# A change to a kernel

A Trainium2 kernel in raw Bass. Each change is traced through the code before it is run; then its result is given, and at the end why.

## The inputs

From the reference program:

~~~python
kernel_name = 'mk_gps_d2_gnn_r16_65ac3d'
~~~

The reference program's inputs, by name, type and shape:

~~~text
x: float32 [1250, 768]
src: int32 [21250]
dst: int32 [21250]
L0_gnn_W1: float32 [768, 768]
L0_gnn_a_src1: float32 [4, 192]
L0_gnn_a_dst1: float32 [4, 192]
L0_gnn_b1: float32 [768]
L0_gnn_W2: float32 [768, 768]
L0_gnn_a_src2: float32 [4, 192]
L0_gnn_a_dst2: float32 [4, 192]
L0_gnn_b2: float32 [768]
L0_mix_qkv_w: float32 [2304, 768]
L0_mix_qkv_b: float32 [2304]
L0_mix_proj_w: float32 [768, 768]
L0_mix_proj_b: float32 [768]
L0_mix_rf: float32 [256, 96]
L0_ffn_router_w: float32 [4, 768]
L0_ffn_router_b: float32 [4]
L0_ffn_w1: float32 [4, 768, 1536]
L0_ffn_b1: float32 [4, 1536]
L0_ffn_w2: float32 [4, 1536, 768]
L0_ffn_b2: float32 [4, 768]
L0_ffn_ln_g: float32 [768]
L0_ffn_ln_b: float32 [768]
L1_gnn_W1: float32 [768, 768]
L1_gnn_att_src1: float32 [768]
L1_gnn_att_dst1: float32 [768]
L1_gnn_b1: float32 [768]
L1_gnn_W2: float32 [768, 768]
L1_gnn_att_src2: float32 [768]
L1_gnn_att_dst2: float32 [768]
L1_gnn_b2: float32 [768]
L1_mix_Wq: float32 [768, 768]
L1_mix_bq: float32 [768]
L1_mix_Wk: float32 [768, 768]
L1_mix_bk: float32 [768]
L1_mix_Wv: float32 [768, 768]
L1_mix_bv: float32 [768]
L1_mix_Wo: float32 [768, 768]
L1_mix_bo: float32 [768]
L1_ffn_router_w: float32 [8, 768]
L1_ffn_w1: float32 [8, 128, 768]
L1_ffn_w2: float32 [8, 768, 128]
~~~

## The kernel

This version passes the check below. Parts that the changes do not touch are left out, as marked.

~~~python
import concourse.bass as bass
from concourse import mybir
from contextlib import ExitStack
F32 = mybir.dt.float32
BF16 = mybir.dt.bfloat16
U16 = mybir.dt.uint16
I32 = mybir.dt.int32
U32 = mybir.dt.uint32
ALU = mybir.AluOpType
ACT = mybir.ActivationFunctionType
AX = mybir.AxisListType.X
N, D = 1250, 768
T, NT = 125, 10
KD = D // 128
# ... lines 15 to 18 left out
CH = [(0, 500), (500, 500), (1000, 250)]
TG = [(0, 4), (4, 4), (8, 2)]
HALF = D // 2
CNT = N * N + T
NEG_BIG = -1.0e30
LN_EPS = 1e-5
SLOPE = 0.2
H0, C0 = 4, 192
MH, MD, RF = 8, 96, 256
HID, HM = 1536, 12
E1, I1 = 8, 128
VBANKS, ABANKS = 5, 3
def front(layer):
    if layer > 1:
        seq = [("h", (t, 0)) for t in range(NT)] + [("asrow", 0)]
        for t in range(NT):
# ... lines 35 to 46 stand in the diff
def plan():
    V, A = [], []
    def turned(stage, groups=range(3)):
# ... lines 50 to 57 stand in the diff
            if what == "h":
                A.append(("h", layer) + i)
            elif what == "asrow":
                A.extend(("asrow", layer, i, q) for q in range(3))
            elif what == "rows":
                rows(i)
        if heads > 1:
            for h in range(heads - 1):
                rows(h + 1)
            V.extend(("acc", layer, h, b) for h in range(heads) for b in range(5))
# ... lines 68 to 71 left out
    for t in range(NT):
        for half in range(2):
            V.append(("v", t, half))
            for _ in range(2):
                if keys:
                    V.append(keys.pop(0))
    V.extend(keys)
    def qk(h):
        V.extend((x, h, c) for x in "qk" for c in range(3))
    qk(0)
    for h in range(MH):
        A.append(("kn", h))
        A.extend(("qn", h, c) for c in range(3))
        A.extend(("pk", h, i) for i in range(5))
        A.extend(("pq", h, m, c) for m in range(2) for c in range(3))
        V.append(("kv", h))
# ... lines 88 to 98 left out
    V.append(("logits",))
    for u in range(11):
        if u < 10:
            A.extend(("f1", u, i) for i in range(6))
# ... lines 103 to 105 left out
    A.extend(("q1", m, 0) for m in range(KD))
    turned("ln1", (1, 2))
    A.extend(("q1", m, c) for c in (1, 2) for m in range(KD))
# ... lines 109 to 118 left out
    A.extend(("g1", 0, i) for i in range(4))
    turned("lng", (2,))
    V.append(("router",))
    A.extend(("g1", 1, i) for i in range(4))
    V.append(("imp",))
    for c in range(6):
        if 1 < c < 5:
            A.extend(("g1", c, i) for i in range(4))
# ... lines 127 to 130 left out
    return V, A
def gps_kernel(nc, w, out):
    V_LIST, A_LIST = plan()
    V_AT = {name: i for i, name in enumerate(V_LIST)}
    A_AT = {name: i for i, name in enumerate(A_LIST)}
    counts = [nc.dram_tensor(f"count_matrix{i}", [CNT, 1], F32).ap() for i in range(2)]
    ct_dram = nc.dram_tensor("ct_saved", [T, NT * N], U16).ap()
    neg_dram = nc.dram_tensor("neg_saved", [T, NT * N], BF16).ap()
    res = [nc.dram_tensor(f"residual{i}", [N, D], F32).ap() for i in range(5)]
    XMID0, X1, X2, XMID1, X3 = range(5)
    ctx = ExitStack()
    with ctx:
        def sem(name):
            return ctx.enter_context(nc.semaphore(name))
        ARENA = 53200
        arena = ctx.enter_context(nc.sbuf_tensor("arena", [128, ARENA], F32))
# ... lines 147 to 149 left out
        def mem(at, *shape):
            n = 1
            for s in shape:
                n *= s
            assert at + n <= ARENA, (at, shape)
            v = arena[:, at:at + n]
            if len(shape) == 1:
                return v
            names = "abcd"[:len(shape)]
            return v.rearrange(f"p ({' '.join(names)}) -> p {' '.join(names)}",
# ... lines 160 to 166 stand in the diff
        Y = mem(C_AT, NT, D)
        NEG = arena[:, C_AT:C_AT + 6250].bitcast(BF16).rearrange("p (a b) -> p a b", a=NT)
# ... lines 169 to 174 stand in the diff
            n = 1
            for s in shape:
                n *= s
            at = used[0]
            used[0] += n
            assert used[0] <= ROW_AT
            return mem(at, *shape) if shape else None
        IDENT = small(128)
        ONES = small(1)
        STATS = small(2, 2, 6)
        MV = small(NT, 2)
        STD = small(NT)
        RSTD, NMR = small(NT), small(NT)
        VAR = small(NT)
        SC2 = small(2, H0, NT)
        ASC, ADC = SC2[:, 0], SC2[:, 1]
        AS2, MX, EM, P1C, P2C = (small(H0, NT) for _ in range(5))
        RS = small(12)
        RS2 = small(12)
        POOLC = small(KD)
        LG = small(4)
        RB = small(4)
        CMP, CMP2 = small(4, 4), small(4, 4)
        LT4 = small(4, 4)
        IOTA4 = small(4)
        RANK = small(4)
        SEL = small(2, 4)
        TMP4 = small(2, 4)
        IDXF = small(2)
        LV = small(2)
        IDXI = small(2).bitcast(I32)
        GATE = small(2)
        CO = small(16)
        IS = small(2, 4)
# ... lines 209 to 215 stand in the diff
        V0 = mem(B_AT, NT, MH, MD + 1)
        AT = mem(B_AT, KD, N)
        QK_AT = F_AT
        QKW = [mem(QK_AT + i * 1152, 2, KD, MD) for i in range(2)]
        QT, KT, Q2, K2 = (mem(QK_AT + 2304 + i * N, N) for i in range(4))
        PQ = mem(QK_AT + 7304, 2, N)
# ... lines 222 to 224 left out
        def in_d(*shape):
# ... lines 226 to 230 left out
            assert d[0] <= W_AT
# ... lines 232 to 236 left out
        HALVES = in_d(128)
        SRCI, DSTI = in_d(EC).bitcast(I32), in_d(EC).bitcast(I32)
        SRCF, DSTF, KEY, SEEN, COUNT, FIRSTF, IDXE = (in_d(EC) for _ in range(7))
        IDX_I = in_d(EC).bitcast(I32)
        TRASHI, TRASH = in_d(1).bitcast(I32), in_d(1)
        LOWER = in_d(T)
# ... lines 243 to 249 stand in the diff
        ET4 = [mem(F_AT + i * N, N) for i in range(4)]
        ET1 = [mem(F_AT + i * 2500, NT, 250) for i in range(2)]
        E2_AT = F_AT + 5000
        E24 = [mem(E2_AT + i * N, N) for i in range(2)]
        E21 = mem(E2_AT, NT, 250)
        PROW = [[mem(F_AT + 7500 + (2 * s + i) * N, N) for i in range(2)] for s in range(2)]
        ASROW = [mem(F_AT + 12500, N), mem(F_AT + 3750, N)]
        WA_PART = [[mem(F_AT + at + i * n, n) for i in range(2)]
                   for at, n in ((12500, C0), (12500, C0), (9216, D), (10000, D))]
        assert F_AT + 13750 <= K_AT
        CS = [[mem(F_AT + (2 * s + i) * N, N) for i in range(2)] for s in range(2)]
        W1 = mem(D_AT, KD, HID)
        W2 = mem(D_AT + KD * HID, HM, D)
        HB_AT = D_AT + KD * HID + HM * D
# ... lines 264 to 267 left out
        SLOT_F = [mem(B_AT + 6000 + i * D, D) for i in range(2)]
        QT1 = mem(D_AT, KD, N)
        K1 = mem(C_AT, NT, D)
        V1 = mem(B_AT, NT, KD, 129)
        WQ = mem(B_AT, KD, D)
        WF = [mem(F_AT + i * KD * D, KD, D) for i in range(2)]
        TE = [mem(F_AT + 9216 + i * 500, 500) for i in range(2)]
        TR = [mem(F_AT + 10216 + i * 500, 500) for i in range(2)]
        KVB = mem(F_AT + 11216, KD, 130)
        BQ1 = mem(F_AT + 12002, KD)
        NBQ1 = mem(F_AT + 12008, KD)
        SLOT_1 = [mem(F_AT + 12014 + i * D, D) for i in range(2)]
        assert F_AT + 12014 + 2 * D <= K_AT
        GW1 = mem(D_AT, KD, E1 * I1)
        GW2 = mem(D_AT + KD * E1 * I1, E1, D)
        G_AT = D_AT + KD * E1 * I1 + E1 * D
        GA = [mem(G_AT + i * 2000, E1, 250) for i in range(2)]
        SLOT_2 = [mem(G_AT + 4000 + i * D, D) for i in range(2)]
# ... lines 286 to 296 left out
        v_filled, a_filled = sem("v_filled"), sem("a_filled")
        v_drained, a_drained = sem("v_drained"), sem("a_drained")
# ... lines 299 to 319 left out
        gw_loaded = [sem(f"gat_weight_loaded{i}") for i in range(4)]
        grow_loaded = [sem(f"gat_rows_loaded{i}") for i in range(4)]
        as_made, p_made, h_ones = sem("source_scores_made"), sem("target_scores_made"), sem("h_ones_made")
        gatb_loaded = sem("gat1_bias_loaded")
        slopes_made, larger_made = sem("slopes_made"), sem("larger_made")
# ... lines 325 to 341 left out
        dve_step, act_step, pool_step = sem("dve_step"), sem("act_step"), sem("pool_step")
# ... lines 343 to 345 left out
        def _(pe):
            count = {"V": 0, "A": 0}
            def fill(ring, name):
                at, banks, drained = (V_AT, BANKS_V, v_drained) if ring == "V" else (A_AT, BANKS_A, a_drained)
                i = at[name]
                assert i == count[ring], (name, i, count[ring])
                count[ring] += 1
                if i >= len(banks):
                    pe.wait_ge(drained, i - len(banks) + 1)
                return banks[i % len(banks)]
            def mm(o, lhsT, rhs, start, stop, share=False):
                return pe.matmul(o, lhsT, rhs, start=start, stop=stop, skip_group_check=share)
# ... lines 358 to 367 left out
            def turned(stage, g=2):
                pe.wait_ge(a_drained, A_AT[("tr", stage, g, KD - 1)] + 1)
            def natural_product(ring, name, weight, n, xt, blocks=KD, n0=0, tile=0):
                b = fill(ring, name)
                for k in range(blocks):
                    last = mm(b[0:T, 0:n], xt[:, k, tile * T:(tile + 1) * T], weight[:, k, n0:n0 + n],
                              k == 0, k == blocks - 1)
                last.then_inc(v_filled if ring == "V" else a_filled, 1)
# ... lines 376 to 396 left out
                    natural_product("V", ("v", t, half), W, HALF, XT, n0=half * HALF, tile=t)
# ... lines 398 to 413 left out
            for h in range(MH):
                pe.wait_ge(squares_made, 6 * h + 6)
                b = fill("A", ("kn", h))
                for t in range(NT):
                    last = mm(b[0:T, t:t + 1], K2[0:MD, t * T:(t + 1) * T], HALVES[0:MD, 0:1], True, True)
                last.then_inc(a_filled, 1)
                for c, (n0, n) in enumerate(CH):
                    b = fill("A", ("qn", h, c))
                    mm(b[0:MD + 1, 0:n], HALVES[0:MD, 0:MD + 1], Q2[0:MD, n0:n0 + n], True, True).then_inc(a_filled, 1)
                pe.wait_ge(v_drained, V_AT[("k", h, 2)] + 1)
                for i in range(5):
                    b = fill("A", ("pk", h, i))
                    for j in range(2):
                        t = 2 * i + j
                        last = mm(b[0:T, j * RF:(j + 1) * RF], KT[0:MD, t * T:(t + 1) * T], RFT[0:MD, :], True, True)
                    last.then_inc(a_filled, 1)
                pe.wait_ge(a_drained, A_AT[("qn", h, 2)] + 1)
                for m in range(2):
                    for c, (n0, n) in enumerate(CH):
                        b = fill("A", ("pq", h, m, c))
                        mm(b[:, 0:n], RFT[0:MD + 1, m * 128:(m + 1) * 128], QT[0:MD + 1, n0:n0 + n],
                           True, True).then_inc(a_filled, 1)
                pe.wait_ge(a_drained, A_AT[("pk", h, 4)] + 1)
                pe.wait_ge(v_ones, 1)
                pe.wait_ge(v_drained, V_AT[("v", NT - 1, 1)] + 1)
                b = fill("V", ("kv", h))
                for m in range(2):
                    for t in range(NT):
                        last = mm(b[:, m * 97:(m + 1) * 97], PK[0:T, t, m * 128:(m + 1) * 128], V0[0:T, t, h, :],
# ... lines 443 to 446 left out
                pe.wait_ge(a_drained, A_AT[("pq", h, 1, 2)] + 1)
                pe.wait_ge(v_drained, V_AT[("kv", h)] + 1)
                for i in range(2):
                    b = fill("V", ("num", h, i))
                    for j in range(5):
                        t = 5 * i + j
                        for m in range(2):
                            last = mm(b[0:T, j * 97:(j + 1) * 97], PQ[:, m, t * T:(t + 1) * T], KV0[:, m, :],
# ... lines 455 to 460 left out
            for j in range(NT):
                for half in range(2):
                    natural_product("V", ("proj", j, half), W, HALF, AT, n0=half * HALF, tile=j)
                pe.wait_ge(count_summed, j + 1)
                for g, (t0, n) in enumerate(TG):
                    b = fill("V", ("mask", j, g))
# ... lines 467 to 470 left out
            def column_rows(name, col):
                for q, (t0, n) in enumerate(TG):
                    b = fill("A", name + (q,))
                    for i in range(n):
                        last = pe.transpose(b[:, i * T:(i + 1) * T], col[0:T, t0 + i:t0 + i + 1].to_broadcast([T, 128]),
                                            IDENT[0:T, 0:T])
# ... lines 477 to 491 stand in the diff
                        pe.wait_ge(as_made, layer + 1)
# ... lines 493 to 505 stand in the diff
                pe.wait_ge(a_drained, A_AT[("h", layer, NT - 1, 1)] + 1)
                for h in range(H0):
                    banks = [None] * 5
                    for j in range(NT):
                        n = (layer * H0 + h) * NT + j
                        pe.wait_ge(et_made, n + 1)
                        for t in range(NT):
                            if j == 0 and t % 2 == 0:
                                banks[t // 2] = fill("V", ("acc", layer, h, t // 2))
                            o = banks[t // 2][0:T, (t % 2) * (C0 + 1):(t % 2 + 1) * (C0 + 1)]
                            last = mm(o, ET4[n % 4][0:T, t * T:(t + 1) * T], HN4[0:T, j, h, :],
                                      j == 0 and t % 2 == 0, j == NT - 1, share=True)
                            if j == NT - 1 and t % 2 == 1:
                                last.then_inc(v_filled, 1)
                        if j < NT - 1:
                            last.then_inc(et_used, 1)
# ... lines 522 to 527 stand in the diff
                gat_front(layer)
                pe.wait_ge(a_drained, A_AT[("h", layer, NT - 1, 1)] + 1)
                for g in range(5):
                    pe.wait_ge(et_made, 80 + (layer - 2) * 5 + g + 1)
                    for tt in range(2):
                        for p in range(2):
                            b = fill("V", ("acc", layer, g, 2 * tt + p))
                            n = HALF + p
                            for j in range(NT):
                                last = mm(b[0:T, 0:n], ET1[g % 2][0:T, j, tt * T:(tt + 1) * T],
                                          HN1[0:T, j, p * HALF:p * HALF + n], j == 0, j == NT - 1)
                            last.then_inc(v_filled, 1)
            gat4(0)
            pe.wait_ge(v_drained, V_AT[("acc", 0, H0 - 1, 4)] + 1)
# ... lines 542 to 547 left out
            b = fill("V", ("logits",))
            for k in range(KD):
                last = mm(b[:, 0:4], POOLC[:, k:k + 1].to_broadcast([128, 128]), RW0[:, k, :], k == 0, k == KD - 1)
            last.then_inc(v_filled, 1)
            for u in range(11):
                if u < 10:
                    e, c = divmod(u, 5)
                    for i in range(6):
                        if c == 0:
                            pe.wait_ge(f1_first[i] if e == 0 else f1_loaded[e], 16)
                        b = fill("A", ("f1", u, i))
                        for j in range(2):
                            m = 2 * i + j
                            for k in range(KD):
                                last = mm(b[:, j * 250:(j + 1) * 250], W1[:, k, m * 128:(m + 1) * 128],
                                          XT[:, k, c * 250:(c + 1) * 250], k == 0, k == KD - 1)
                        last.then_inc(a_filled, 1)
                if u > 0:
# ... lines 566 to 568 left out
                    for i in range(4):
                        tt, half = divmod(i, 2)
                        b = fill("V", ("f2", u - 1, i))
                        for m in range(HM):
                            last = mm(b[0:T, 0:HALF], HB[(u - 1) % 2][:, m, tt * T:(tt + 1) * T],
                                      W2[:, m, half * HALF:(half + 1) * HALF], m == 0, m == HM - 1)
                        last.then_inc(v_filled, 1)
            def q1(c):
                n0, n = CH[c]
                for m in range(KD):
                    b = fill("A", ("q1", m, c))
                    for k in range(KD):
                        last = mm(b[:, 0:n], WQ[:, k, m * 128:(m + 1) * 128], XT[:, k, n0:n0 + n], k == 0, k == KD - 1)
# ... lines 582 to 591 left out
            for t in range(NT):
                for half in range(2):
                    natural_product("V", ("k1", t, half), WF[1], HALF, XT, n0=half * HALF, tile=t)
# ... lines 595 to 597 left out
                    natural_product("V", ("v1", t, half), WF[0], HALF, XT, n0=half * HALF, tile=t)
# ... lines 599 to 622 left out
                    natural_product("V", ("proj1", t, half), WF[1], HALF, AT, n0=half * HALF, tile=t)
# ... lines 624 to 680 left out
        def _(act):
            count = [0]
            own = [0]
            def bank(name):
                i = A_AT[name]
                assert i == count[0], (name, i, count[0])
                count[0] += 1
                return BANKS_A[i % ABANKS]
            def turn(stage, into, bias=None, groups=range(3)):
                for g in groups:
                    t0, n = TG[g]
                    for k in range(KD):
                        act.wait_ge(a_filled, A_AT[("tr", stage, g, k)] + 1)
                        b = bank(("tr", stage, g, k))
                        o, i = into[:, k, t0 * T:(t0 + n) * T], b[:, 0:n * T]
                        if bias is None:
                            act.activation(o, i, ACT.Copy).then_inc(a_drained, 1)
                        else:
                            act.activation(o, i, ACT.Relu, bias=bias[:, k:k + 1]).then_inc(a_drained, 1)
# ... lines 700 to 718 left out
            def squares(h):
                for i, x in enumerate("qk"):
                    for c, (n0, n) in enumerate(CH):
                        act.wait_ge(v_drained, V_AT[(x, h, c)] + 1)
                        src, dst = ((QT, Q2), (KT, K2))[i]
                        act.activation(dst[0:MD, n0:n0 + n], src[0:MD, n0:n0 + n], ACT.Square).then_inc(squares_made, 1)
            squares(0)
            for h in range(MH):
                act.wait_ge(a_filled, A_AT[("kn", h)] + 1)
                b = bank(("kn", h))
                act.activation(KN[0:T, :], b[0:T, 0:NT], ACT.Copy).then_inc(a_drained, 1)
                for c, (n0, n) in enumerate(CH):
                    act.wait_ge(a_filled, A_AT[("qn", h, c)] + 1)
                    b = bank(("qn", h, c))
                    act.activation(QT[MD:MD + 1, n0:n0 + n], b[MD:MD + 1, 0:n], ACT.Copy).then_inc(a_drained, 1)
                act.wait_ge(a_drained, A_AT[("kn", h)] + 1)
                for i in range(5):
                    act.wait_ge(a_filled, A_AT[("pk", h, i)] + 1)
                    b = bank(("pk", h, i))
# ... lines 738 to 740 left out
                    last.then_inc(a_drained, 1)
                for m in range(2):
                    for c, (n0, n) in enumerate(CH):
                        act.wait_ge(a_filled, A_AT[("pq", h, m, c)] + 1)
                        b = bank(("pq", h, m, c))
                        act.activation(PQ[:, m, n0:n0 + n], b[:, 0:n], ACT.Exp).then_inc(a_drained, 1)
# ... lines 747 to 749 left out
            def rows(layer, h, parts=range(2)):
                for i in parts:
                    for q, (t0, n) in enumerate(TG):
                        act.wait_ge(a_filled, A_AT[("p", layer, h, i, q)] + 1)
                        b = bank(("p", layer, h, i, q))
                        act.activation(PROW[h % 2][i][:, t0 * T:(t0 + n) * T], b[:, 0:n * T],
                                       ACT.Copy).then_inc(a_drained, 1)
            def step4(layer, i):
                h, j = divmod(i, NT)
                n = layer * H0 * NT + i
                act.wait_ge(a_drained, A_AT[("p", layer, h, 1, 2)] + 1)
                m = n - 4
                if m >= 0:
                    ml, mh, mj = m // (H0 * NT), m // NT % H0, m % NT
                    if mj < NT - 1:
                        act.wait_ge(et_used, (ml * H0 + mh) * (NT - 1) + mj + 1)
                    else:
                        act.wait_ge(v_filled, V_AT[("acc", ml, mh, 4)] + 1)
                act.activation(ET4[n % 4][0:T, :], PROW[h % 2][0][0:T, :], ACT.Exp, bias=ASC[0:T, h, j:j + 1])
                if n >= 2:
                    act.wait_ge(larger_made, n - 1)
                act.activation(E24[n % 2][0:T, :], PROW[h % 2][1][0:T, :], ACT.Exp,
                               bias=AS2[0:T, h, j:j + 1]).then_inc(slopes_made, 1)
                if j in (7, 9) and h + 1 < H0:
                    rows(layer, h + 1, [j // 8])
            def step1(layer, i):
                n = 80 + (layer - 2) * 5 + i
                act.wait_ge(a_drained, A_AT[("p", layer, 0, 1, 2)] + 1)
# ... lines 778 to 780 left out
                for j in range(NT):
                    act.activation(ET1[i % 2][0:T, j, :], PROW[0][0][0:T, cols], ACT.Exp, bias=ASC[0:T, 0, j:j + 1])
# ... lines 783 to 786 left out
            def gat(layer):
                heads = H0 if layer < 2 else 1
                step = step4 if layer < 2 else step1
# ... lines 790 to 792 left out
                        act.wait_ge(slot_stored[k], 240)
                done = 0
                for what, i in front(layer):
                    if what == "h":
                        t, half = i
                        act.wait_ge(a_filled, A_AT[("h", layer, t, half)] + 1)
# ... lines 799 to 805 stand in the diff
                            if half == 0:
                                act.activation(SC2[0:T, :, 0, t], b[0:T, 0:2], ACT.Copy)
                                v = b[0:T, 2:HALF + 2]
                        act.activation(o, v, ACT.Copy).then_inc(a_drained, 1)
                    elif what == "asrow":
                        if i > 1:
                            act.wait_ge(max_done, layer * H0 + i - 1)
                        for q, (t0, n) in enumerate(TG):
                            act.wait_ge(a_filled, A_AT[("asrow", layer, i, q)] + 1)
                            b = bank(("asrow", layer, i, q))
                            act.activation(ASROW[i % 2][:, t0 * T:(t0 + n) * T], b[:, 0:n * T],
                                           ACT.Copy).then_inc(a_drained, 1)
                    elif what == "rows":
                        rows(layer, i)
                    else:
                        step(layer, i)
                        done = i + 1
                for i in range(done, H0 * NT if layer < 2 else 5):
                    step(layer, i)
# ... lines 825 to 832 left out
            turn("gat0", XT, BC[0])
# ... lines 834 to 837 left out
            turn("lnf", XT, groups=(0,))
            deviation(1, 2)
            normalise(1, 2)
            turn("lnf", XT, groups=(1, 2))
            act.wait_ge(routed, 1)
            act.activation(GATE[:, 1:2], LV[:, 1:2], ACT.Exp).then_inc(gate_exp, 1)
            for u in range(10):
# ... lines 845 to 849 left out
                for i in range(6):
                    act.wait_ge(a_filled, A_AT[("f1", u, i)] + 1)
                    b = bank(("f1", u, i))
# ... lines 853 to 856 left out
                    last.then_inc(a_drained, 1)
# ... lines 858 to 867 left out
            turn("ln1", XT, groups=(0,))
            pair_deviation(8)
            act.wait_ge(m1_small, 64)
            act.activation(NBQ1, BQ1, ACT.Copy, scale=-1.0).then_inc(act_step, 1)
            own[0] += 1
            act.wait_ge(act_step, own[0])
            n_te = 0
            for c, (n0, n) in enumerate(CH):
                if c == 1:
                    turn("ln1", XT, groups=(1, 2))
                for m in range(KD):
                    if (c, m) == (0, 2):
                        pair_deviation(9)
                    act.wait_ge(a_filled, A_AT[("q1", m, c)] + 1)
# ... lines 882 to 887 left out
                    act.activation(TR[n_te % 2][:, 0:n], b[:, 0:n], ACT.Relu, bias=BQ1[:, m:m + 1]).then_inc(a_drained, 1)
                    act.wait_ge(act_step, own[0])
                    act.activation(e, e, ACT.Exp, scale=-1.0).then_inc(te_made, 1)
                    n_te += 1
            for t in range(NT):
                for half in range(2):
# ... lines 894 to 896 left out
                    act.activation(e, K1[0:T, t, half * HALF:(half + 1) * HALF], ACT.Relu, scale=-1.0).then_inc(act_step, 1)
                    own[0] += 1
                    act.wait_ge(act_step, own[0])
# ... lines 900 to 910 left out
            def up1(c):
                for i in range(4):
                    act.wait_ge(a_filled, A_AT[("g1", c, i)] + 1)
                    b = bank(("g1", c, i))
                    act.activation(GA[c % 2][:, 2 * i:2 * i + 2, :], b[:, 0:500].rearrange("p (a b) -> p a b", a=2),
                                           ACT.Silu).then_inc(a_drained, 1)
# ... lines 917 to 924 left out
        def _(dve):
            count = [0]
            own = [0]
            def bank(name):
                i = V_AT[name]
                assert i == count[0], (name, i, count[0])
                count[0] += 1
                return BANKS_V[i % VBANKS]
            def step(ins):
                ins.then_inc(dve_step, 1)
                own[0] += 1
                return own[0]
            def after(n):
                if n > 0:
                    dve.wait_ge(dve_step, n)
            def now(ins):
                after(step(ins))
# ... lines 942 to 980 left out
            dve.scalar_tensor_tensor(KEY[0:T], SRCF[0:T], float(N), DSTF[0:T], ALU.mult, ALU.add).then_inc(keys_made, 1)
# ... lines 982 to 985 left out
            def key_group():
# ... lines 987 to 989 left out
                for j in range(min(KEYG, EC - i * KEYG)):
                    c = i * KEYG + j
                    row = b[0:T, j * T:(j + 1) * T]
                    after(scratch[c % 2])
                    step(dve.tensor_scalar(EQ[c % 2][0:T], row, KEY[0:T, c:c + 1], 0.0, ALU.is_equal, ALU.add,
                                           accum_out=COUNT[0:T, c:c + 1]))
                    ins = dve.scalar_tensor_tensor(EQL[c % 2][0:T], row, KEY[0:T, c:c + 1], LOWER[0:T], ALU.is_equal,
                                                   ALU.mult, accum_out=SEEN[0:T, c:c + 1])
                    if j < KEYG - 1 and c < EC - 1:
                        scratch[c % 2] = step(ins)
                    else:
                        ins.then_inc(v_drained, 1)
                        dve.wait_ge(v_drained, V_AT[("key", i)] + 1)
                        scratch[c % 2] = own[0]
                if i % 5 == 4 or i == NKEY - 1:
# ... lines 1005 to 1007 left out
                    step(dve.tensor_scalar(s(FIRSTF), s(SEEN), 1.0, None, ALU.min))
# ... lines 1009 to 1013 left out
            for t in range(NT):
                for half in range(2):
                    dve.wait_ge(v_filled, V_AT[("v", t, half)] + 1)
                    b = bank(("v", t, half))
                    dve.tensor_tensor(V0[0:T, t, 4 * half:4 * half + 4, 0:MD],
                                              b[0:T, 0:HALF].rearrange("p (a b) -> p a b", a=4),
                                              ROW[0][0:T, half * HALF:(half + 1) * HALF].rearrange("p (a b) -> p a b", a=4),
# ... lines 1021 to 1026 left out
            def qk(h):
                for i, x in enumerate("qk"):
                    for c, (n0, n) in enumerate(CH):
                        dve.wait_ge(v_filled, V_AT[(x, h, c)] + 1)
                        b = bank((x, h, c))
                        dve.tensor_scalar((QT, KT)[i][0:MD, n0:n0 + n], b[0:MD, 0:n], QKB[0:MD, i, h:h + 1],
                                                  float(MD) ** -0.5, ALU.add, ALU.mult).then_inc(v_drained, 1)
            qk(0)
            for h in range(MH):
                dve.wait_ge(v_filled, V_AT[("kv", h)] + 1)
                b = bank(("kv", h))
# ... lines 1038 to 1040 left out
                for i in range(2):
                    dve.wait_ge(v_filled, V_AT[("num", h, i)] + 1)
                    b = bank(("num", h, i))
# ... lines 1044 to 1048 left out
                                              r.unsqueeze(2).to_broadcast([T, 5, MD]), ALU.mult).then_inc(v_drained, 1)
            slots_used = [0]
            def slot(slots):
                n = slots_used[0]
                slots_used[0] += 1
                dve.wait_ge(slot_loaded[n % 2], 16 * (n // 2 + 1))
                return slots[n % 2][0:T]
# ... lines 1056 to 1062 stand in the diff
                for k in blocks:
                    for h in range(heads):
                        for i, row in enumerate((a_s, a_d)):
                            cols = slice(h * width, (h + 1) * width)
# ... lines 1067 to 1073 stand in the diff
                                tok[i] = step(ins)
            tok = [0, 0]
            def project(name, slots, bias, between, before=lambda t: None):
                for t in range(NT):
                    before(t)
                    s = slot(slots)
                    now(dve.tensor_tensor(s, s, bias[0:T], ALU.add))
                    for half in range(2):
                        dve.wait_ge(v_filled, V_AT[(name, t, half)] + 1)
                        b = bank((name, t, half))
                        o = s[:, half * HALF:(half + 1) * HALF]
                        dve.tensor_tensor(o, b[0:T, 0:HALF], o, ALU.add).then_inc(v_drained, 1)
                    dve.wait_ge(v_drained, count[0])
# ... lines 1087 to 1094 left out
            def mask(j):
                dve.wait_ge(count_summed, j + 1)
                step(dve.tensor_copy(CT[0:T, j, :], CS[j % 2][0][0:T]))
                for g, (t0, n) in enumerate(TG):
                    dve.wait_ge(v_filled, V_AT[("mask", j, g)] + 1)
                    b = bank(("mask", j, g))
                    dve.tensor_scalar(NEG[0:T, t0:t0 + n, j * T:(j + 1) * T],
# ... lines 1102 to 1104 left out
                    score_weights(0, [j - 3])
            dve.wait_ge(gatb_loaded, 16)
            now(dve.tensor_tensor(ROW[1][0:T], ROW[1][0:T], ROW[5][0:T], ALU.add))
            project("proj", SLOT_M, ROW[1], mask, count_sum)
            after(own[0])
            for k in range(2):
                dve.wait_ge(slot_stored[k], 80)
# ... lines 1112 to 1126 stand in the diff
                    dve.wait_ge(a_drained, A_AT[("asrow", layer, h, 2)] + 1)
                    for t in range(NT):
                        if layer > 0 and h == 0 and t % 2 == 0:
                            dve.wait_ge(neg_loaded[t // 2], 16 * layer)
                        after(tok[n % 2])
                        ins = dve.tensor_tensor_reduce(E24[n % 2][0:T, :], NEG[0:T, t, :], ASROW[h % 2][0:T, :], 1.0, -3e38,
                                                       ALU.add, ALU.max, MX[0:T, h, t:t + 1])
                        if t < NT - 1:
                            tok[n % 2] = step(ins)
                        else:
                            ins.then_inc(max_done, 1)
                            heads_done[0] += 1
# ... lines 1139 to 1150 stand in the diff
                dve.wait_ge(mask_saved, 32)
                def drain_head(h):
                    for k in range(5):
                        dve.wait_ge(v_filled, V_AT[("acc", layer, h, k)] + 1)
                        b = bank(("acc", layer, h, k))
                        v = b[0:T, 0:2 * (C0 + 1)].rearrange("p (a b) -> p a b", a=2)
# ... lines 1157 to 1165 left out
                        for i in range(2):
# ... lines 1167 to 1169 left out
                            if i == 0:
                                step(last)
                        last.then_inc(v_drained, 1)
                        if h < H0 - 1:
                            continue
                        dve.wait_ge(v_drained, count[0])
                        after(own[0])
                        if h == H0 - 1:
                            for i in range(2):
                                step(dve.bn_stats(STATS4[0:T, 2 * k + i, h, :], Y[0:T, 2 * k + i, cols]))
                            after(own[0])
                            for i in range(2):
                                t = 2 * k + i
                                step(dve.bn_aggr(MV[0:T, t, :], STATS4[0:T, t].rearrange("p a b -> p (a b)")))
# ... lines 1184 to 1187 left out
                    if layer == 1 and h == H0 - 1:
                        scale(1, 2)
                for i in range(H0 * NT):
                    n = layer * H0 * NT + i
# ... lines 1192 to 1194 left out
                    dve.tensor_tensor(et, et, E24[n % 2][0:T], ALU.max).then_inc(larger_made, 1)
# ... lines 1196 to 1199 left out
                    if layer == 1 and h > 0 and 3 <= j < 8:
                        dve.wait_ge(v_drained, V_AT[("acc", layer, h - 1, 4)] + 1)
                        after(own[0])
                        for t in (2 * j - 6, 2 * j - 5):
                            step(dve.bn_stats(STATS4[0:T, t, h - 1, :], Y[0:T, t, (h - 1) * C0:h * C0]))
                    if layer == 0 and 13 <= i < 13 + KD:
                        score_weights(1, [i - 13])
                drain_head(H0 - 1)
            def gat1(layer):
# ... lines 1209 to 1212 left out
                def drain_group(g):
                    for tt in range(2):
# ... lines 1215 to 1221 left out
                        for p, b in enumerate((b0, b1)):
                            o = Y[0:T, t, p * HALF:(p + 1) * HALF]
                            if layer == 2:
                                dve.tensor_scalar(o, b[0:T, 0:HALF], r, None, ALU.mult).then_inc(v_drained, 1)
                                continue
                            dve.wait_ge(y_loaded[g], 32)
                            dve.scalar_tensor_tensor(o, b[0:T, 0:HALF], r, o, ALU.mult, ALU.add).then_inc(v_drained, 1)
                        if layer == 3:
                            dve.wait_ge(v_drained, count[0])
# ... lines 1231 to 1255 left out
            for g, (n0, n) in enumerate(CH):
                dve.wait_ge(a_drained, A_AT[("tr", "lnf", g, KD - 1)] + 1)
# ... lines 1258 to 1260 left out
            dve.tensor_scalar(POOLC[:, :], POOLC[:, :], 1.0 / N, None, ALU.mult).then_inc(pooled, 1)
# ... lines 1262 to 1265 left out
            dve.wait_ge(v_drained, count[0])
# ... lines 1267 to 1283 left out
            dve.tensor_tensor(LV[:, 1:2], LV[:, 1:2], LV[:, 0:1], ALU.subtract).then_inc(routed, 1)
# ... lines 1285 to 1296 left out
            def clamp(u, i):
                dve.wait_ge(a_drained, A_AT[("f1", u, i)] + 1)
                s = slice(2 * i, 2 * i + 2)
                dve.tensor_scalar(TB[:, s, :], HB[u % 2][:, s, :], 30.0, None, ALU.min).then_inc(clamped, 1)
            def ratio(u, i):
# ... lines 1302 to 1307 left out
                ins = dve.tensor_tensor(t_, t_, x, ALU.mult)
                if i == 5:
                    ins.then_inc(t_made, 1)
# ... lines 1311 to 1317 left out
            def pair_output(c):
                dve.wait_ge(v_drained, count[0])
# ... lines 1320 to 1357 left out
            for u in range(11):
# ... lines 1359 to 1374 left out
                if u > 0:
                    e, c = divmod(u - 1, 5)
                    for i in range(4):
# ... lines 1378 to 1381 left out
                        dve.scalar_tensor_tensor(o, b[0:T, 0:HALF], GATE[0:T, e:e + 1], o, ALU.mult, ALU.add).then_inc(v_drained, 1)
# ... lines 1383 to 1396 left out
            for t in range(NT):
                for half in range(2):
# ... lines 1399 to 1401 left out
                    dve.tensor_tensor(K1[0:T, t, cols], b[0:T, 0:HALF], ROW[2][0:T, cols], ALU.add).then_inc(v_drained, 1)
                    dve.wait_ge(v_drained, count[0])
# ... lines 1404 to 1454 left out
            dve.tensor_tensor(PR[0:T], v, wide(RMX), ALU.subtract).then_inc(v_drained, 1)
            dve.wait_ge(v_drained, count[0])
# ... lines 1457 to 1475 left out
            dve.wait_ge(v_drained, count[0])
# ... lines 1477 to 1481 left out
            for c in range(6):
                if c < 5:
                    for i in range(4):
                        dve.wait_ge(a_drained, A_AT[("g1", c, i)] + 1)
# ... lines 1486 to 1489 left out
                if c > 0:
                    for i in range(4):
# ... lines 1492 to 1497 left out
                        dve.tensor_tensor(o, b[0:T, 0:HALF], o, ALU.add).then_inc(v_drained, 1)
                        if half == 1:
                            dve.wait_ge(v_drained, count[0])
# ... lines 1501 to 1503 left out
        def _(pool):
            made = [0]
            def const(ins):
                ins.then_inc(consts_made, 1)
# ... lines 1508 to 1539 left out
            pool.wait_ge(a_filled, A_AT[("q1", KD - 1, 2)] + 1)
# ... lines 1541 to 1545 left out
            pool.memset(HN1[0:T, :, D:D + 1], 1.0).then_inc(h_ones, 1)
# ... lines 1547 to 1552 left out
        def _(sp):
            def load(o, i, s):
                sp.dma_start(o, i).then_inc(s, 16)
            def row_load(k, name, s):
                load(ROW[k], w[name].to_broadcast([128, D]), s)
            def vf(name):
                sp.wait_ge(v_filled, V_AT[name] + 1)
            def af(name):
                sp.wait_ge(a_filled, A_AT[name] + 1)
# ... lines 1562 to 1566 left out
            load(W, w["mix0_wv"], wv_loaded)
# ... lines 1568 to 1574 left out
            for k in range(2):
                load(counts[k][0:N * N, :].rearrange("(p c n) o -> p c (n o)", p=T, c=NT),
                     ZERO[0:T].unsqueeze(1).to_broadcast([T, NT, N]), zeros_written)
                load(counts[k][N * N:CNT, :], ZERO[0:T, 0:1], zeros_written)
# ... lines 1579 to 1585 left out
            load(W, w["mix0_wp"], wp_loaded)
# ... lines 1587 to 1591 left out
            def residual(n_pass, src, slots, dst, beside=lambda t: None, reused=lambda t: None):
                def get(t):
                    n = n_pass * NT + t
                    load(slots[n % 2][0:T], src[t * T:(t + 1) * T, :], slot_loaded[n % 2])
                get(0)
                get(1)
                beside(0)
                beside(1)
                for t in range(NT):
# ... lines 1601 to 1605 left out
                    if t + 2 < NT:
                        sp.wait_ge(slot_stored[n % 2], stores[n % 2])
                        reused(t)
                        get(t + 2)
                        beside(t + 2)
                for k in range(2):
                    sp.wait_ge(slot_stored[k], stores[k])
            def tiles_load(src):
                for i in range(5):
                    load(Y[0:T, 2 * i:2 * i + 2, :], src[250 * i:250 * (i + 1), :].rearrange("(a p) d -> p a d", a=2),
                         y_loaded[i])
            def tiles_store(dst, i):
# ... lines 1618 to 1624 stand in the diff
                if j >= 2:
                    vf(("mask", j - 2, 2))
                    sp.wait_ge(v_drained, V_AT[("mask", j - 2, 0)] + 1)
                if j < NT:
                    for k in range(2):
# ... lines 1630 to 1636 stand in the diff
            load(ct_dram, CT[0:T].rearrange("p a b -> p (a b)"), mask_saved)
            load(neg_dram, NEG[0:T].rearrange("p a b -> p (a b)"), mask_saved)
            sp.wait_ge(mask_saved, 32)
            def mask_load(stage, pieces=range(5)):
                for i in pieces:
                    if i % 2 == 0:
                        af(("tr", stage, i // 2, KD - 1))
                    load(NEG[0:T, 2 * i:2 * i + 2, :].rearrange("p a b -> p (a b)"), neg_dram[:, 2 * i * N:(2 * i + 2) * N],
# ... lines 1645 to 1649 left out
            sp.wait_ge(max_done, 2 * H0)
            tiles_load(res[XMID0])
            for i in range(5):
                sp.wait_ge(v_drained, V_AT[("acc", 1, H0 - 1, i)] + 1)
# ... lines 1654 to 1660 left out
            for s in range(2):
                load(ROW[2 + s], w["ffn0_b2"][bass.DynSlice(chosen[s], 1), :].to_broadcast([128, D]), frow_loaded)
# ... lines 1663 to 1688 left out
            load(WS[:, :, 2:], w["gat2_w"], gw_loaded[2])
# ... lines 1690 to 1693 left out
            residual(2, res[X2], SLOT_1, res[XMID1],
                     lambda t: mask_load("mix1", {0: (0, 1), 7: (2, 3), 9: (4,)}.get(t, ())))
# ... lines 1696 to 1698 left out
            load(WS[:, :, 2:], w["gat3_w"], gw_loaded[3])
            mask_load("gat1")
            sp.wait_ge(max_done, 2 * H0 + 2)
# ... lines 1702 to 1743 left out
    for i, (layer, n) in enumerate(((0, 1), (0, 2), (1, 1), (1, 2))):
# ... lines 1745 to 1764 left out
~~~

## The check

Each version is built for the chip and then run in the instruction-level simulator with its race detector on. The run must end, and the outputs must be finite and agree with the reference within bounds. A version can fail by a data race, a semaphore race, a deadlock, NaN or inf, wrong values, a read of memory that it has not written, or a refusal by the build. The simulator fills memory that was never written with NaN and refuses most reads of bytes that still belong to an earlier tile.

## Change 1, to the kernel above

~~~diff
--- before.py
+++ after.py
@@ -35,12 +35,12 @@
             seq.append(("h", (t, 1)))
             seq += {3: [("rows", 0), ("step", 0)], 7: [("step", 1)]}.get(t, [])
         return seq
-    seq = [("asrow", 0), ("asrow", 1)]
+    seq = [("h", (t, 0)) for t in range(NT)] + [("asrow", 0), ("asrow", 1)]
     for t in range(NT):
-        seq += [("h", (t, 0)), ("h", (t, 1))]
-        seq += {2: [("asrow", 2)], 4: [("asrow", 3)]}.get(t, [])
+        seq.append(("h", (t, 1)))
+        seq += {3: [("asrow", 2)], 7: [("asrow", 3)]}.get(t, [])
         if layer == 1:
-            seq += {7: [("rows", 0), ("step", 0)], 8: [("step", 1)], 9: [("step", 2)]}.get(t, [])
+            seq += {5: [("rows", 0), ("step", 0)], 8: [("step", 1)]}.get(t, [])
     if layer == 0:
         seq.append(("rows", 0))
     return seq
@@ -50,8 +50,6 @@
         A.extend(("tr", stage, g, k) for g in groups for k in range(KD))
     def gat(layer):
         heads = H0 if layer < 2 else 1
-        if layer < 2:
-            V.append(("sc", layer))
         def rows(h):
             A.extend(("p", layer, h, i, q) for i in range(2) for q in range(3))
         for what, i in front(layer):
@@ -160,7 +158,7 @@
                                **{k: s for k, s in zip(names[1:], shape[1:])})
         XT_AT, B_AT, C_AT, D_AT = 0, 7500, 15260, 22940
         W_AT = D_AT + 6250
-        F_AT = W_AT + KD * (D + 2)
+        F_AT = W_AT + KD * (D + 8)
         ROW_AT = ARENA - 6 * D
         K_AT = ROW_AT - 838
         XT = mem(XT_AT, KD, N)
@@ -169,6 +167,7 @@
         CT = arena[:, D_AT:D_AT + 6250].bitcast(U16).rearrange("p (a b) -> p a b", a=NT)
         W = mem(W_AT, KD, D)
         WS = mem(W_AT, KD, D + 2)
+        WS8 = mem(W_AT, KD, D + 8)
         ROW = [mem(ROW_AT + i * D, D) for i in range(6)]
         used = [K_AT]
         def small(*shape):
@@ -209,7 +208,6 @@
         B1C = small(2, HM)
         RW0 = small(KD, 4)
         RZ2 = small(2, 3, 2)
-        WA = small(KD, 2, H0)
         BC = [small(KD) for _ in range(2)]
         POOL3 = small(KD, 3)
         STATS4 = ROW[5][:, 0:NT * H0 * 6].rearrange("p (a b c) -> p a b c", a=NT, b=H0)
@@ -243,7 +241,7 @@
         EQ = [in_d(T) for _ in range(2)]
         EQL = [in_d(T) for _ in range(2)]
         SLOT_M = [mem(F_AT + 5000 + i * D, D) for i in range(2)]
-        WG0 = mem(F_AT + 7500, KD, D)
+        WG0 = mem(F_AT + 7500, KD, D + 8)
         ZERO = in_d(N)
         HN4 = mem(B_AT, NT, H0, C0 + 1)
         HN1 = mem(B_AT, NT, D + 1)
@@ -477,15 +475,9 @@
                     last.then_inc(a_filled, 1)
             def gat_front(layer):
                 heads = H0 if layer < 2 else 1
-                weight = (WG0, W, WS, WS)[layer]
+                weight = (WG0, WS8, WS, WS)[layer]
+                scores = 2 * heads
                 pe.wait_ge(wa_made, layer + 1)
-                if layer < 2:
-                    b = fill("V", ("sc", layer))
-                    for t in range(NT):
-                        for k in range(KD):
-                            last = mm(b[0:T, t * 2 * heads:(t + 1) * 2 * heads], XT[:, k, t * T:(t + 1) * T],
-                                      WA[:, k, :, 0:heads], k == 0, k == KD - 1)
-                    last.then_inc(v_filled, 1)
                 pe.wait_ge(h_ones, 1 + layer // 2)
                 for what, i in front(layer):
                     if what == "asrow":
@@ -493,13 +485,9 @@
                         column_rows(("asrow", layer, i), ASC[:, i, :])
                     elif what == "h":
                         t, half = i
-                        if layer < 2:
-                            natural_product("A", ("h", layer) + i, weight, HALF, XT, n0=half * HALF, tile=t)
-                        else:
-                            natural_product("A", ("h", layer) + i, weight, HALF + 2 - 2 * half, XT,
-                                            n0=half * (HALF + 2), tile=t)
+                        natural_product("A", ("h", layer) + i, weight, HALF + scores * (1 - half), XT,
+                                        n0=half * (HALF + scores), tile=t)
                     elif what == "rows":
-                        pe.wait_ge(p_made, layer + 1)
                         rows(layer, i)
             def gat4(layer):
                 gat_front(layer)
@@ -522,6 +510,7 @@
                         if j in (3, 5) and h + 1 < H0:
                             rows(layer, h + 1, [j // 4])
             def rows(layer, h, parts=range(2)):
+                pe.wait_ge(p_made, (0, H0, 2 * H0, 2 * H0 + 1)[layer] + h + 1)
                 for i in parts:
                     column_rows(("p", layer, h, i), (P1C, P2C)[i][:, h, :])
             def gat1(layer):
@@ -799,7 +788,12 @@
                         b = bank(("h", layer, t, half))
                         if heads > 1:
                             o = HN4[0:T, t, 2 * half:2 * half + 2, 0:C0]
-                            v = b[0:T, 0:HALF].rearrange("p (a b) -> p a b", a=2)
+                            v = b[0:T, 0:HALF]
+                            if half == 0:
+                                act.activation(SC2[0:T, :, :, t], b[0:T, 0:2 * H0].rearrange("p (a h) -> p a h", a=2),
+                                               ACT.Copy)
+                                v = b[0:T, 2 * H0:HALF + 2 * H0]
+                            v = v.rearrange("p (a b) -> p a b", a=2)
                         else:
                             o = HN1[0:T, t, half * HALF:(half + 1) * HALF]
                             v = b[0:T, 0:HALF]
@@ -1056,7 +1050,8 @@
             def score_weights(layer, blocks):
                 heads = H0 if layer < 2 else 1
                 a_s, a_d = (ROW[2], ROW[3], ROW[0], ROW[1], ROW[0], ROW[4], ROW[1], ROW[2])[2 * layer:2 * layer + 2]
-                weight = (WG0, W, WS[:, :, 2:], WS[:, :, 2:])[layer]
+                scores = (WG0, WS8, WS, WS)[layer]
+                weight = scores[:, :, 2 * heads:]
                 width = D // heads
                 dve.wait_ge(grow_loaded[layer], 32 if layer == 1 else 48)
                 dve.wait_ge(gw_loaded[layer], 16)
@@ -1067,7 +1062,7 @@
                             after(tok[i])
                             ins = dve.tensor_tensor_reduce(WA_PART[layer][i], weight[:, k, cols], row[:, cols], 1.0, 0.0,
                                                            ALU.mult, ALU.add,
-                                                           WA[:, k, i, h:h + 1] if layer < 2 else WS[:, k, i:i + 1])
+                                                           scores[:, k, i * heads + h:i * heads + h + 1])
                             if (k, h, i) == (KD - 1, heads - 1, 1):
                                 ins.then_inc(wa_made, 1)
                             else:
@@ -1112,15 +1107,7 @@
             def gat_front(layer):
                 heads = H0 if layer < 2 else 1
                 hs = slice(0, heads)
-                if layer < 2:
-                    dve.wait_ge(v_filled, V_AT[("sc", layer)] + 1)
-                    b = bank(("sc", layer))
-                    v = b[0:T, 0:2 * heads * NT].rearrange("p (t a h) -> p a h t", t=NT, a=2)
-                    step(dve.tensor_copy(ADC[0:T, hs], v[:, 1]))
-                    dve.tensor_copy(ASC[0:T, hs], v[:, 0]).then_inc(v_drained, 1)
-                    dve.wait_ge(v_drained, count[0])
-                else:
-                    dve.wait_ge(a_drained, A_AT[("h", layer, NT - 1, 0)] + 1)
+                dve.wait_ge(a_drained, A_AT[("h", layer, NT - 1, 0)] + 1)
                 dve.tensor_scalar(AS2[0:T, hs], ASC[0:T, hs], SLOPE, None, ALU.mult).then_inc(as_made, 1)
                 n = 0
                 for h in range(heads):
@@ -1139,12 +1126,11 @@
                             dve.wait_ge(max_done, heads_done[0])
                             tok[n % 2] = own[0]
                         n += 1
-                after(own[0])
-                now(dve.tensor_tensor(EM[0:T, hs], ADC[0:T, hs], MX[0:T, hs], ALU.add))
-                now(dve.scalar_tensor_tensor(EM[0:T, hs], EM[0:T, hs], SLOPE, EM[0:T, hs], ALU.mult, ALU.max))
-                now(dve.tensor_tensor(P1C[0:T, hs], ADC[0:T, hs], EM[0:T, hs], ALU.subtract))
-                dve.scalar_tensor_tensor(P2C[0:T, hs], ADC[0:T, hs], SLOPE, EM[0:T, hs], ALU.mult,
-                                         ALU.subtract).then_inc(p_made, 1)
+                    now(dve.tensor_tensor(EM[0:T, h], ADC[0:T, h], MX[0:T, h], ALU.add))
+                    now(dve.scalar_tensor_tensor(EM[0:T, h], EM[0:T, h], SLOPE, EM[0:T, h], ALU.mult, ALU.max))
+                    now(dve.tensor_tensor(P1C[0:T, h], ADC[0:T, h], EM[0:T, h], ALU.subtract))
+                    dve.scalar_tensor_tensor(P2C[0:T, h], ADC[0:T, h], SLOPE, EM[0:T, h], ALU.mult,
+                                             ALU.subtract).then_inc(p_made, 1)
             heads_done = [0]
             def gat4(layer):
                 gat_front(layer)
@@ -1618,7 +1604,7 @@
                 load(dst[250 * i:250 * (i + 1), :].rearrange("(a p) d -> p a d", a=2), Y[0:T, 2 * i:2 * i + 2, :],
                      y_stored[i])
             vf(("num", MH - 1, 1))
-            load(WG0, w["gat0_w"], gw_loaded[0])
+            load(WG0[:, :, 8:], w["gat0_w"], gw_loaded[0])
             for k in range(2):
                 sp.wait_ge(added[k], 16 * (EC // 2))
             def count_load(j):
@@ -1630,7 +1616,7 @@
                         load(CS[j % 2][k][0:T], counts[k][j * T * N:(j + 1) * T * N, :].rearrange("(p n) o -> p (n o)", p=T),
                              count_loaded[j % 2])
             residual(0, x, SLOT_M, res[XMID0], count_load)
-            load(W, w["gat1_w"], gw_loaded[1])
+            load(WS8[:, :, 8:], w["gat1_w"], gw_loaded[1])
             row_load(0, "gat1_as", grow_loaded[1])
             row_load(1, "gat1_ad", grow_loaded[1])
             sp.wait_ge(v_drained, V_AT[("mask", NT - 1, 2)] + 1)
~~~

### Trace

1. The hunks in order.
- `front`: layers 0 and 1 emit ten `("h", (t, 0))`, then asrow 0 and 1, then the second halves with asrow 2 at t=3 and asrow 3 at t=7. Layer 1 gets rows 0 and step 0 at t=5 and step 1 at t=8.
- `plan`: ring V loses `("sc", layer)`.
- Layout: `F_AT` moves by 36 words, `WS8` is added, `WA` is removed, and `WG0` widens to D+8.
- PE `gat_front`: the score matmuls go, and h half 0 takes 384+2·heads columns. The `p_made` wait moves into `rows`, per head.
- ACT: an extra copy fills `SC2` from half 0.
- DVE `score_weights`: writes into the weight's leading columns.
- DVE `gat_front`: waits on `a_drained`. The EM/P1C/P2C block moves inside the head loop, with one `p_made` per head.
- SP: loads gat0 and gat1 weights into columns 8 onward.

2. Space. `F_AT` = 29190 + 6·776 = 33846. `ROW_AT` = 53200 − 4608 = 48592 and `K_AT` = 47754. `F_AT + 13750` = 47596, below `K_AT` by 158 words. `SLOT_1` ends at F_AT+13550. `WG0` covers F_AT+7500 to F_AT+12156, and `WA_PART[0]` begins at F_AT+12500. `WS8` ends exactly at `F_AT`. Everything fits.

3. PSUM width and shapes. Half 0 uses n = 392 and half 1 n = 384 starting at column 392, so the weight ends at 776. 392 fp32 are within the 512 of a bank. The score copy goes from [T,2,4] to `SC2[0:T, :, :, t]`, also [T,2,4]. The order i·heads+h in `scores[:, k, i * heads + h...]` matches `"p (a h) -> p a h"`. For layers 2 and 3 it reduces to column i, as before.

4. Who writes the score columns before PE reads them? DVE writes them, and the last write increments `wa_made`, which PE awaits. The first writes come after `gw_loaded[layer]`. For layer 0 that load follows `vf(("num", MH - 1, 1))`, so PE is finished with `PQ`, which lies under `WG0`. For layer 1 the load follows the residual pass, whose stores need the projections that read `W`. The old bytes are free.

5. Does `PROW[0]` (F_AT+7500) overwrite `WG0` too early? In layer 0 rows 0 is last in `front`. ACT copies only after `a_filled` for p, and PE matmuls complete in program order after the h products. Closed.

6. Ring order and deadlock. Plan, PE and ACT all walk `front`, so their indices agree. PE reaches asrow 0 after all first halves, and DVE makes `AS2` after `A_AT[("h", layer, NT-1, 0)]` drains. Asrow 2 on ACT needs `max_done` for head 0, which needs only asrow 0. The `p_made` targets are h+1, 4+h+1, 9 and 10, and DVE makes 4+4+1+1. In layer 1, step 0 (n=40) needs `et_used` ≥ 3·9+7 = 34 and `larger_made` ≥ 39, both met by layer 0. No cycle appears.

7. What did the old `p_made` wait protect? One increment per layer came after all four heads' maxima. So `rows(layer, 0)`, and through it `step4(layer, 0)`, ran only after every `tensor_tensor_reduce` of the front. Those instructions write the full elementwise sum to `E24[n % 2][0:T, :]` as scratch. `step4` on ACT writes the same `E24[n % 2]` (from F_AT+5000) with its Exp. Is that order still present?

8. Layer 0 by hand. DVE finishes head 0 and head 1 and raises `p_made` to 2. ACT passes asrow 2 on `max_done` ≥ 1 and asrow 3 on `max_done` ≥ 2. PE's rows 0 waits only for `p_made` ≥ 1. ACT then drains p for head 0 and enters step 0, n=0:
- `act.wait_ge(a_drained, A_AT[("p", layer, 0, 1, 2)] + 1)` is met;
- m = −4, so there is no `et_used` wait;
- n < 2, so there is no `larger_made` wait;
- it writes `E24[0]`, and step 1 writes `E24[1]`.

DVE's heads 2 and 3 make 20 reductions, ten into each of `E24[0]` and `E24[1]`. ACT has seen at most that head 1 is done. Head 3 waits for asrow 3's drain, which precedes step 0 on ACT and so orders nothing against the later Exp. Neither side waits for the other.

9. Layer 1. ACT reaches step 0 at t=5, before asrow 3 is issued. Only `max_done` ≥ 5 (head 0) is proved. Head 3 must wait for asrow 3, later in ACT's order, so its scratch sums land after step 0's Exp in `E24[0]`. DVE's later `tensor_tensor(et, et, E24[n % 2][0:T], ALU.max)` would then use an overwritten buffer. Values would be wrong too, but the unordered pair comes first, in layer 0.

10. Could `ET4[3]` collide with `ASROW[1]`, both at F_AT+3750? Step 3 follows step 2, which waits `larger_made` ≥ n−1, and DVE makes that only after its whole front. That pair is ordered; steps 0 and 1 have no such wait for `E24`.

11. The removed `after(own[0])`: EM for head h reads `MX` at t=8, whose `dve_step` is not awaited. The last reduction's `max_done` is awaited on the same FIFO queue, and it was issued later. The Trainium skill's VectorE page says a same-engine read after write needs a semaphore. Whether the later instruction's increment covers the earlier write is left open; the verdict does not need it.

12. Layers 2 and 3 have one head, so `p_made` still follows every reduction there.

13. Left-out ACT lines 790 to 792 precede the front loop and lines 825 to 832 follow the steps; the path between asrow 3 and step 0 is printed. The skill's overview says engines are independent and unsynchronised access to one memory is a hazard. The first fault expected is ACT's `E24` writes in layer 0, steps 0 and 1, against DVE's scratch writes for heads 2 and 3. It is unordered on every schedule, so the race detector should report it before any wrong value is compared.

Verdict before the run: it fails with a data race (chance of passing: 4 in 100).

### Result

The version failed with a data race.

~~~text
RaceCondition: Single-core race (core 0)
WRITE(arena) without proper synchronization with prior op WRITE(arena) which is DVE instruction #835, but this WRITE is only synchronized with DVE instructions through #802.
Prior Instruction I-11344 : DVE TENSOR_TENSOR_REDUCE_ADD_MAX wait:S[dve_step]>=516 out=[dt.float32@arena_set+38846:[[53200, 125], [1, 1250]], dt.float32@arena_set+48119:[[53200, 125], [1, 1]]] in=[dt.bfloat16@arena_set+33020:[[106400, 125], [1, 1250]], dt.float32@arena_set+37596:[[53200, 125], [1, 1250]], -300000000000000000000000000000000000000, 1] isa_opcode=174 verify=True op_name=TENSOR_TENSOR_REDUCE_ADD_MAX rd1_en=True subdim=0 shape=CustomDveShape.TTSS imm2=0.0 row=2 perf_max=0 stateful=False 
Current Instruction I-8143 : ACT Activation out=[dt.float32@arena_set+38846:[[53200, 125], [1, 1250]]] in=[dt.float32@arena_set+42596:[[53200, 125], [1, 1250]], dt.float32@arena_set+48047:[[53200, 125], [1, 1]], 1, 0] func=ActivationFunctionType.Exp  update:S[slopes_made]++1
~~~

## Trying a fix

Steps 7 to 9 found this fault. Column 38846 is F_AT+5000, `E24[0]`. DVE's `TENSOR_TENSOR_REDUCE_ADD_MAX` #835 writes it; its second output 48119 is `MX` for head 3, t=2. ACT's Exp in layer 0, step 0, is synchronised only through #802. `step4` needs a wait on all four maxima; layer 1 must issue asrow 3 first.

~~~diff
--- before.py
+++ after.py
@@ -41,5 +41,5 @@
         seq += {3: [("asrow", 2)], 7: [("asrow", 3)]}.get(t, [])
         if layer == 1:
-            seq += {5: [("rows", 0), ("step", 0)], 8: [("step", 1)]}.get(t, [])
+            seq += {5: [("rows", 0)], 8: [("step", 0)], 9: [("step", 1)]}.get(t, [])
     if layer == 0:
         seq.append(("rows", 0))
@@ -756,4 +756,6 @@
                         act.wait_ge(v_filled, V_AT[("acc", ml, mh, 4)] + 1)
                 act.activation(ET4[n % 4][0:T, :], PROW[h % 2][0][0:T, :], ACT.Exp, bias=ASC[0:T, h, j:j + 1])
+                if i == 0:
+                    act.wait_ge(max_done, (layer + 1) * H0)
                 if n >= 2:
                     act.wait_ge(larger_made, n - 1)
~~~

`max_done` at 4 and 8 orders step 0's second Exp and everything later on ACT behind all scratch sums of that layer. The new risk is deadlock: head 3 needs asrow 3, which now precedes step 0 on ACT in both layers. Rows 0 keeps its ring position, so no index moves. A second fault may still hide in the later layers or in the per-head reads of `MX`, though heads 0 and 1 seem to have passed that point. Chance of passing: 84 in 100.

The patched version passed the check.

The pass confirms that waiting for `max_done` at 4 and 8 closes the race; the patched version was not run on a chip. The patch cures the fault: the scratch sums and the Exps still share `E24`, now in a fixed order. The wait stands after step 0's first Exp, so that Exp, into `ET4`, is not held behind the maxima; only the second Exp and what follows it are. It gives up the overlap of step 0's second Exp, and of all ACT work after it, with the heads' reductions. In layer 1, steps 0 and 1 move to t=8 and t=9, a hunk no run tested alone.

## Why change 1 failed

The rule, from the message and the overview of the Trainium skill: two engines' accesses to the same SBUF bytes, at least one of them a write, need a chain of semaphore waits that orders them. Before the change, one `p_made` per layer, raised after all four heads' maxima, protected `E24` from steps 0 and 1.

A chip would be harmed (not run): in layer 1, head 3's sums overwrite step 0's Exp before DVE's `ALU.max` reads it.

The trace in hindsight. Steps 7 and 8 decided it: the single late `p_made` had guarded `E24`, and step 0 lost that guard. Step 9 mattered for the repair as well: with asrow 3 left behind step 0 in layer 1, a wait for all four maxima would have deadlocked.

The recounts of `F_AT` 33846, 47596, the 158 spare words and 34 and 39 hold.

Step 9's overwrite in layer 1 is ruled out in the patched version, where step 0 waits for `max_done` ≥ 8. Step 11 left open whether awaiting `max_done` covers `MX` at t=8. The patched version keeps those lines, so the checker accepts them, which settles nothing for the chip. How the message counts #802 and #835 cannot be rebuilt from the printed code.

To carry over. When one late semaphore increment is split into earlier ones, list every buffer the old wait guarded, including the throwaway elementwise output of a reduction, and check it against what the released engine writes first.
